# A change to a kernel

A Trainium2 kernel in raw Bass. Each change is traced through the code before it is run; then its result is given, and at the end why.

## The inputs

From the reference program:

~~~python
kernel_name = 'mk_gnn_resnorm_d1_gnn_r8_1e477b'
_drawn_inputs = setup_inputs
def setup_inputs(seed: int=0):
    np.random.seed(seed)
    _w = jnp.asarray
    def _rec_inputs():
        import jax
        import jax.numpy as jnp
        _gk = jax.random.key(seed)
        x = -8.776e-05 + 1 * jax.random.normal(jax.random.fold_in(_gk, 1), (1250, 512), jnp.float32)
        _s = jax.random.randint(jax.random.fold_in(_gk, 2), (10000,), 0, 1250, jnp.int32)
        _d = jax.random.randint(jax.random.fold_in(_gk, 3), (10000,), 0, 1250, jnp.int32)
        _loop = jnp.arange(1250, dtype=jnp.int32)
        src = jnp.concatenate([_s, _d, _loop])
        dst = jnp.concatenate([_d, _s, _loop])
        _o = jnp.argsort(dst, stable=True)
        src = src[_o]
        dst = dst[_o]
        return (x, src, dst)
    x, src, dst = _rec_inputs()
    def _L0_gnn_setup():
        import jax, jax.numpy as jnp
        import numpy as np
        N_NODES = 1250
        IN_F = 512
        OUT_F = 512
        N_EDGES = 20000
        GRID_SIZE = 5
        SPLINE_ORDER = 3
        ALPHA = 0.2
        def _grid():
            step = 2.0 / GRID_SIZE
            return jnp.arange(-SPLINE_ORDER, GRID_SIZE + SPLINE_ORDER + 1, dtype=jnp.float32) * step - 1.0
        def _b_splines(x, grid):
            x = x[..., None]
            bases = ((x >= grid[:-1]) & (x < grid[1:])).astype(x.dtype)
            for p in range(1, SPLINE_ORDER + 1):
                left = (x - grid[:-(p + 1)]) / (grid[p:-1] - grid[:-(p + 1)]) * bases[..., :-1]
                right = (grid[p + 1:] - x) / (grid[p + 1:] - grid[1:-p]) * bases[..., 1:]
                bases = left + right
            return bases
        key = jax.random.key(seed)
        k1, k2, k3, k4, k5, k6 = jax.random.split(key, 6)
        h = jax.random.normal(k1, (N_NODES, IN_F), dtype=jnp.float32)
        edge_index = jax.random.randint(k2, (2, N_EDGES), 0, N_NODES, dtype=jnp.int64)
        xav = float(np.sqrt(2.0 / (IN_F + OUT_F))) * 1.414
        W = jax.random.normal(k3, (IN_F, OUT_F), dtype=jnp.float32) * xav
        a = jax.random.normal(k4, (2 * OUT_F, 1), dtype=jnp.float32) * float(np.sqrt(2.0 / (2 * OUT_F + 1)))
        base_w = jax.random.normal(k5, (OUT_F, IN_F), dtype=jnp.float32) * xav
        n_coef = GRID_SIZE + SPLINE_ORDER
        spline_w = jax.random.normal(k6, (OUT_F, IN_F, n_coef), dtype=jnp.float32) * 0.1
        return {'h': h, 'W': W, 'a': a, 'base_w': base_w, 'spline_w': spline_w, 'edge_index': edge_index}
    _L0_gnn_all = _L0_gnn_setup()
    _L0_gnn_in = {k: v for k, v in _L0_gnn_all.items() if k in ('W', 'a', 'base_w', 'spline_w')}
    del _L0_gnn_all
    return {'x': x, 'src': src, 'dst': dst, 'L0_gnn_W': _L0_gnn_in['W'], 'L0_gnn_a': _L0_gnn_in['a'], 'L0_gnn_base_w': _L0_gnn_in['base_w'], 'L0_gnn_spline_w': _L0_gnn_in['spline_w']}
def setup_inputs(seed=0):
    import zlib
    import numpy as np
    out = dict(_drawn_inputs(seed))
    spreads = {}
    factors = {}
    for name, (base, spread) in spreads.items():
        noise = np.random.default_rng([zlib.crc32(name.encode()), seed]).standard_normal(out[name].shape)
        drawn = base * np.exp(spread * noise) if base else spread * noise
        out[name] = jnp.asarray(drawn.astype(out[name].dtype))
    for name, factor in factors.items():
        out[name] = (out[name] * factor).astype(out[name].dtype)
    return out
~~~

## The kernel

This version passes the check below. Parts that the changes do not touch are left out, as marked.

~~~python
import math
from contextlib import ExitStack
import concourse.bass as bass
from concourse import mybir
N = 1250
F = 512
NC = 168
NBLK = NC // 2
NCP = 176
NT = 10
RP = 1280
LASTP = N - 128 * (NT - 1)
DW = 50
ND = N // DW
CW = DW * NT
LW = 32
LND = RP // LW
MV = LW * NT
TB = 8
NB = NC // TB
# ... lines 21 to 28 stand in the diff
STEP, HALFWAY = 75.25, (NC - 1) / 2
def reach(t):
    return WIDE - (WIDE - NARROW) * ((t - HALFWAY) / HALFWAY) ** 2
def groups():
    found, b = [], 0
    while b < NB:
        n = 1 if b in SINGLE or b + 1 in SINGLE else 2
        found.append((b, n))
# ... lines 37 to 44 stand in the diff
    most = max(reach(t) + 1 for t in range(TB * b, TB * (b + n)))
    step = LANES if IN_LANES[g] else 2
    return step * math.ceil(most / step)
REACH = [reach_of(g) for g in GROUP_OF]
def middle(t):
    return MID + PER_BATCH * (t // TB) + PER_TILE * (t % TB)
def stretches(t):
    lo, hi = max(middle(t) - REACH[t // TB], 0), min(middle(t) + REACH[t // TB], ND * CW)
# ... lines 53 to 58 stand in the diff
HALF, NEXT, BEGUN = 512, 880, 500
ALU = mybir.AluOpType
ACT = mybir.ActivationFunctionType
AX = mybir.AxisListType
F32 = mybir.dt.float32
F16 = mybir.dt.float16
BF16 = mybir.dt.bfloat16
F32R = mybir.dt.float32r
# ... lines 67 to 78 stand in the diff
        def sb(name, shape, dt=F32):
            return ctx.enter_context(nc.sbuf_tensor(name, shape, dt))
        def sem(name):
            return ctx.enter_context(nc.semaphore(name))
        PS = ctx.enter_context(nc.psum_tensor("PS", [128, 8, 512], F32))
        ident = sb("ident", [128, 128])
        im = sb("im", [128, MV], F16)
        one_still = sb("one_still", [128, 1, 128], BF16)
        one_moving = sb("one_moving", [128, 1, MV], BF16)
        mk = sb("mk", [128, NCP, 2], F16)
# ... lines 89 to 95 stand in the diff
        lplace = sb("lplace", [128, LND, 2])
        r_size = sb("r_size", [1, 5], U16)
        tile_of = sb("tile_of", [128, 2])
        bound = sb("bound", [128, 2, 2])
# ... lines 100 to 107 left out
        half = sb("half", [128, 1])
        av = sb("av", [128, 4, 2])
        wa = sb("wa", [128, 4, 2])
        bias = sb("bias", [128, 2 * NP + 2])
        s_part = sb("s_part", [128, NT])
        tmax = sb("tmax", [128, NT])
        top = sb("top", [128, LW + 2])
        sm = sb("sm", [128, 3, NT])
        gentle = sb("gentle", [128, N])
        den = sb("den", [128, 2, NT])
        den0 = sb("den0", [128, 2])
        st = sb("st", [128, 5, 6])
        mv = sb("mv", [128, 5, 2])
        sd = sb("sd", [128, 5])
        nb = sb("nb", [128, 5])
        eps = sb("eps", [128, 1])
        arena = sb("arena", [128, 39 * SLOT // 4])
        base = nc.sbuf_base - 39 * SLOT
        def at(name, slot, shape, dt=F32, off=0):
            return nc.alloc_sbuf_tensor_at(name, shape, dt, offset=base + slot * SLOT + off)
        xh = at("xh", 0, [128, NT, F], F32R)
        trow = at("trow", 4, [128, RP])
        t_row = nc.dram_tensor("t_row", (2, RP), F32)
# ... lines 131 to 137 stand in the diff
        xl = at("xl", 15, [128, NT, F], F32R)
        xt = at("xt", 19, [128, 4, RP])
        ph = at("ph", 23, [128, 3, NT, 128], F32R)
# ... lines 141 to 145 left out
        ex = at("ex", 33, [128, 3, RP])
        wt = at("wt", 29, [128, 4, F])
        ei = at("ei", 31, [128, 2, NCP], I32)
        et = at("et", 31, [128, 2, NCP], I32, 1408)
# ... lines 150 to 166 stand in the diff
        left_key = at("left_key", 36, [128, NCP, 2], F32, 2816)
        NSR, NWS, NWR, NLR = 3, 3, 3, 3
# ... lines 169 to 179 left out
        s_edge, s_dn, s_w, s_xt, s_xh, s_xr, s_out = (sem(f"s_{n}") for n in (
            "edge", "dn", "w", "xt", "xh", "xr", "out"))
        s_xa = [sem(f"s_xa{i}") for i in range(2)]
        s_wr = [sem(f"s_wr{i}") for i in range(NWR)]
# ... lines 184 to 199 stand in the diff
                "rt", "war", "wa", "sr", "sc", "tb", "ct", "ovp", "t", "agg", "back", "unit", "tile"))
        units = [(g, h, q) for g in range(2) for h in range(2) for q in range(NP + 1)]
# ... lines 202 to 204 left out
        kept = [v for v in range(HU) if v not in RINGED]
        spl = [u for u in range(NU) if units[u][2]]
# ... lines 207 to 219 stand in the diff
        def taken(w):
            return next(k + 1 for k, (v, n) in enumerate(TAKEN) if v <= w < v + n)
        def within(v, lo, hi):
            return nc.s_assert_within(v, lo, hi, skip_runtime_bounds_check_because=CLAMPED)
        def loaded(e, table, lo, hi, least, most):
            _, v = nc.values_load_multi_w_load_instructions(
# ... lines 226 to 262 left out
        def parts(b, u):
# ... lines 264 to 268 left out
        def _(e):
# ... lines 270 to 326 left out
        def _(e):
            e.iota(im[:, :], [[1, MV]], base=-MV // 2, channel_multiplier=0,
                   allow_small_or_imprecise_dtypes=True).then_inc(s_setup, 1)
            e.iota(mid[:, :], [[PER_BATCH, NCP // TB], [PER_TILE, TB]], base=MID, channel_multiplier=0,
                   allow_small_or_imprecise_dtypes=True).then_inc(s_setup, 1)
            e.iota(tile_of[:, :], [[1, 2]], base=0, channel_multiplier=2,
# ... lines 333 to 340 stand in the diff
            e.affine_select(out=ident[:, :], in_=ident[:, :], compare_op=ALU.not_equal, fill=1.0, base=0,
                            pattern=[[-1, 128]], channel_multiplier=1).then_inc(s_setup, 1)
            e.memset(xh[:, NT - 1, :].bitcast(F32), 0.0).then_inc(s_setup, 1)
# ... lines 344 to 356 stand in the diff
                   allow_small_or_imprecise_dtypes=True).then_inc(s_setup, 1)
            e.iota(way[:, 1, :], [[1, 2]], base=1, channel_multiplier=2,
                   allow_small_or_imprecise_dtypes=True).then_inc(s_setup, 1)
            for p in range(NP):
                e.memset(bias[:, p:p + 1], 5.5 - (p + 2)).then_inc(s_setup, 1)
            for p in range(NP):
                e.memset(bias[:, NP + p:NP + p + 1], 0.5 ** 0.5 * (5.5 - (p + 2))).then_inc(s_setup, 1)
            e.memset(bias[:, 2 * NP:2 * NP + 1], 2.0 * (1 / 6) ** 0.5).then_inc(s_setup, 1)
            e.iota(lplace[:, :, :], [[MV, LND], [0, 2]], base=MV // 2, channel_multiplier=0,
                   allow_small_or_imprecise_dtypes=True).then_inc(s_setup, 1)
            for k in range(4):
                e.memset(limit[:, 1, k:k + 1], (-1.0, 1.0, -1.0, 1.0)[k])
# ... lines 369 to 378 stand in the diff
                            ).then_inc(s_xa[min(part, 1)], 16)
            e.dma_start(xl[0:LASTP, NT - 1, :], x[1152:N, :], accum_op=ALU.add).then_inc(s_xa[1], 16)
            for u in range(NU):
# ... lines 382 to 384 left out
                elif u == 0:
                    e.wait_ge(s_agg, 1)
                elif u == 2:
                    e.wait_ge(s_agg, NT)
# ... lines 389 to 406 stand in the diff
                    hit[g % 2][:, 0:k, 0:2 * m].rearrange("p k (m b) -> p k m b", b=2),
# ... lines 408 to 423 stand in the diff
                    .broadcast_to([128, k, m, 2]),
                    rk[:, TB * b:TB * b + k, :].unsqueeze(2).broadcast_to([128, k, m, 2]), ALU.is_equal).then_inc(s_row, 1)
# ... lines 426 to 432 stand in the diff
                    still8[g % RB][:, 0:k, :].bitcast(I32).rearrange("p k (m b) -> p k m b", b=q),
                    touch[g % 2][:, 0:k, :].unsqueeze(3).broadcast_to([128, k, m, q]),
                    row8[:, TB * b:TB * b + k, :].bitcast(I32).unsqueeze(2).broadcast_to([128, k, m, q]), ALU.mult
                    ).then_inc(s_head, 1)
# ... lines 437 to 444 stand in the diff
                    hit[g % 2][:, 0:k, 0:m].unsqueeze(3).broadcast_to([128, k, m, q]),
                    pat8[:, TB * b:TB * b + k, :].bitcast(I32).unsqueeze(2).broadcast_to([128, k, m, q]), ALU.mult).then_inc(s_mv, 1)
# ... lines 447 to 455 stand in the diff
            m.then_inc(s_reach, 1)
            e.memset(C[:, :, N:RP], 0).then_inc(s_reach, 1)
            e.memset(top[:, 0:LW], -BIG).then_inc(s_touch, 1)
            t = tile_of[0:NBLK, :]
            e.wait_ge(s_setup, SETUP["tile"])
            e.tensor_scalar(bend[0:NBLK, 0, :], t, -HALFWAY, None, ALU.add).then_inc(s_bound, 1)
            e.tensor_scalar(bound[0:NBLK, 0, :], t, STEP, MID - 0.875, ALU.mult, ALU.add).then_inc(s_bound, 1)
            e.tensor_scalar(bound[0:NBLK, 1, :], t, STEP, MID - 0.875 - NT, ALU.mult, ALU.add).then_inc(s_bound, 1)
            e.wait_ge(s_bound, 1)
            e.scalar_tensor_tensor(out=bend[0:NBLK, 1, :], in0=bend[0:NBLK, 0, :], scalar=(NARROW - WIDE) / HALFWAY ** 2,
                                   in1=bend[0:NBLK, 0, :], op0=ALU.mult, op1=ALU.mult).then_inc(s_bound, 1)
            e.wait_ge(s_bound, 4)
            e.scalar_tensor_tensor(out=bound[0:NBLK, 1, :], in0=bend[0:NBLK, 1, :], scalar=WIDE, in1=bound[0:NBLK, 1, :],
                                   op0=ALU.add, op1=ALU.add).then_inc(s_bound, 1)
            e.tensor_scalar(bend[0:NBLK, 1, :], bend[0:NBLK, 1, :], WIDE, None, ALU.add).then_inc(s_bound, 1)
            e.wait_ge(s_bound, 6)
            e.tensor_tensor(bound[0:NBLK, 0, :], bound[0:NBLK, 0, :], bend[0:NBLK, 1, :], ALU.subtract
                            ).then_inc(s_bound, 1)
            e.wait_ge(s_edge, 16)
            e.tensor_scalar(et[:, 0, :], ei[:, 0, :], 7, None, ALU.arith_shift_right).then_inc(s_bits, 1)
            e.tensor_scalar(et[:, 1, :], ei[:, 0, :], 127, None, ALU.bitwise_and).then_inc(s_bits, 1)
# ... lines 477 to 491 stand in the diff
                e.tensor_reduce(mm[0:NBLK, 1, :], dn[0:NBLK, :, :], AX.X, ALU.max).then_inc(s_tab, 1)
            def left_tiles():
                e.wait_ge(s_tab, 2)
                e.wait_ge(s_bound, 7)
                for v in range(2):
                    e.scalar_tensor_tensor(out=outside[0:NBLK, v, :], in0=mm[0:NBLK, v, :], scalar=float(NT),
                                           in1=bound[0:NBLK, v, :], op0=ALU.mult, op1=(ALU.is_lt, ALU.is_gt)[v]
                                           ).then_inc(s_tab, 1)
                e.tensor_scalar(block_of[0:NBLK, :, :], mm[0:NBLK, :, :], 5, None, ALU.arith_shift_right
                                ).then_inc(s_tab, 1)
            def left_any():
                e.wait_ge(s_tab, 4)
                e.tensor_tensor(outside[0:NBLK, 2, :], outside[0:NBLK, 0, :], outside[0:NBLK, 1, :], ALU.max
                                ).then_inc(s_tab, 1)
            def left_ends():
                f = outside[0:NBLK, 2, :]
                e.wait_ge(s_tab, 6)
                e.wait_ge(s_setup, SETUP["up"])
                e.tensor_tensor(ends[0:NBLK, 0:2, :], way[0:NBLK, :, :], f.unsqueeze(1).broadcast_to([NBLK, 2, 2]),
                                ALU.mult).then_inc(s_tab, 1)
                e.scalar_tensor_tensor(out=ends[0:NBLK, 2, :], in0=block_of[0:NBLK, 0, :], scalar=float(LND), in1=f,
                                       op0=ALU.subtract, op1=ALU.mult, reverse0=True).then_inc(s_tab, 1)
                e.scalar_tensor_tensor(out=ends[0:NBLK, 3, :], in0=block_of[0:NBLK, 1, :], scalar=1.0, in1=f,
                                       op0=ALU.add, op1=ALU.mult).then_inc(s_tab, 1)
            def most_of_tiles():
                e.wait_ge(s_rt, 1)
                e.tensor_reduce(most[:, :], PS[0:8, 7, 128:128 + NBLK], AX.X, ALU.max).then_inc(s_tab, 1)
            def most_of_halves():
                e.wait_ge(s_rt, 2)
                e.tensor_reduce(limit[:, 0, :], PS[0:1, 7, 256:264].rearrange("p (k j) -> p k j", j=2), AX.X, ALU.max
                                ).then_inc(s_tab, 1)
# ... lines 523 to 534 left out
            def left_numbers():
                e.wait_ge(s_tab, 15)
                ends_of = limit[:, 4, :].rearrange("p (k j) -> p k j", j=2)
                sizes = r_size[:, 0:4].rearrange("p (k j) -> p k j", j=2)
                e.tensor_copy(sizes[:, :, 0], ends_of[:, :, 0]).then_inc(s_tab, 1)
                e.tensor_tensor(sizes[:, :, 1], ends_of[:, :, 1], ends_of[:, :, 0], ALU.subtract).then_inc(s_tab, 1)
                e.tensor_tensor(turns[:, 1:2], after_block, first_block, ALU.subtract).then_inc(s_tab, 1)
# ... lines 542 to 545 left out
            def left_inside():
                e.wait_ge(s_sq, 1)
                e.wait_ge(s_reach, 2)
                e.tensor_tensor(left_in[:, :], left_sq[:, :], reach_col[:, :], ALU.is_lt).then_inc(s_left, 1)
            def left_keys():
                e.wait_ge(s_left, 1)
                e.scalar_tensor_tensor(out=left_key[:, :, :], in0=left_in[:, :].unsqueeze(2).broadcast_to([128, NCP, 2]),
                                       scalar=30000.0, in1=left_col[:, :].unsqueeze(2).broadcast_to([128, NCP, 2]),
                                       op0=ALU.mult, op1=ALU.add).then_inc(s_left, 1)
            e.wait_ge(s_lk, 1)
            e.wait_ge(s_setup, SETUP["im"])
# ... lines 557 to 606 stand in the diff
                            (0, NC), (1, NC + 1), (0, LND - 1), (1, LND), (1, LND * NC))))
            def greatest_of(j, d, k):
                return e.tensor_tensor_reduce(out=scrap[:, d], in0=trow[:, d], in1=Z[:, j, d], scale=1.0,
                                              scalar=-BIG, op0=ALU.subtract, op1=ALU.max, accum_out=top[:, k:k + 1])
            def bent(j, lo, hi):
                if j >= 3:
                    e.wait_ge(s_t, upto(j - 3, len(pieces(j - 3)) - 1))
                e.wait_ge(s_trow, 16)
                e.wait_ge(s_scol, 4)
# ... lines 616 to 619 left out
            with e.Fori(0, tiles) as j:
# ... lines 621 to 624 left out
                with e.Fori(within(n0, 0, LND * NC), within(n1, 1, LND * NC)) as n:
# ... lines 626 to 629 left out
                    e.tensor_tensor(one_still[:, :, :].rearrange("p k (m b) -> p k m b", b=2), places_of(1),
                                    lk[:, bass.ds(tile, 1), :].unsqueeze(2).broadcast_to([128, 1, 64, 2]), ALU.is_equal
                                    ).then_inc(s_ovs, 1)
                    e.wait_ge(s_ovk, n + 1)
                    e.tensor_tensor(one_moving[:, :, :].rearrange("p k (m b) -> p k m b", b=2),
                                    im[:, :].rearrange("p (m b) -> p m b", b=2).unsqueeze(1),
                                    kk[:, :, :].unsqueeze(2).broadcast_to([128, 1, MV // 2, 2]),
                                    ALU.is_equal).then_inc(s_ovm, 1)
                    e.wait_ge(s_trow, 16)
                    e.wait_ge(s_hole, taken(BY_EVACUATION - 1))
                    e.wait_ge(s_filled, (MARKED - BY_EVACUATION) // 2)
                    e.wait_ge(s_touch, n + 1)
                    greatest_of(0, slice(0, DW * MARKED), LW).then_inc(s_early, 1)
                    e.wait_ge(s_cnt, len(TAKEN))
                    marks(MARKED, ND, 0, NEAR).then_inc(s_near, 1)
                    bent(0, 0, HALF).then_inc(s_first, 1)
                    e.wait_ge(s_early, n + 1)
                    e.wait_ge(s_ovp, n + 1)
                    e.wait_ge(s_near, n + 1)
                    e.tensor_tensor(C[:, :, d], C[:, :, d], PS[:, 7, 0:MV].rearrange("p (b a) -> p a b", a=NT), ALU.add
                                    ).then_inc(s_ova, 1)
                    greatest_of(0, slice(DW * MARKED, N), LW + 1).then_inc(s_late, 1)
                    e.wait_ge(s_ova, n + 1)
                    e.wait_ge(s_late, n + 1)
# ... lines 654 to 678 left out
            def small(j):
# ... lines 680 to 692 left out
            def weigh(j, p=0):
                lo, hi = pieces(j)[p]
# ... lines 695 to 846 left out
        def _(e):
            e.wait_ge(s_bits, 2)
# ... lines 849 to 854 stand in the diff
                e.wait_ge(s_setup, SETUP["im"])
                e.wait_ge(s_mk, 1)
                e.copy(mk_by[:, :], mk[:, TB * b:TB * b + TB, 0]).then_inc(s_by_mk, 1)
                e.wait_ge(s_by_mk, 1)
                for part in range(2):
                    if part:
                        e.wait_ge(s_by, part)
                    for t in range(k):
                        m = e.activation(off[:, t, :], im[:, MV // 2 - h:MV // 2 + h], ACT.Abs,
# ... lines 864 to 870 stand in the diff
                e.wait_ge(s_sr, 1)
                e.copy(strow[0:98, 0, :], PS[0:98, 6, 0:384]).then_inc(s_srow, 1)
                e.mul(strow[0:98, 1, :], PS[0:98, 6, 0:384], SLOPE).then_inc(s_srow, 1)
            def evacuate_counts(w, n):
                ps = PS[:, w % 6:w % 6 + n, 0:CW].rearrange("p w (b a) -> p a w b", a=NT)
                c, z = (t[:, :, DW * w:DW * (w + n)].rearrange("p a (w b) -> p a w b", w=n) for t in (C, Z))
                e.wait_ge(s_ct, LAST_TILE[w + n - 1] + 1)
                e.copy(c, ps).then_inc(s_cnt, 1)
                if w >= BY_EVACUATION:
                    return
                if w == 0:
                    e.wait_ge(s_setup, SETUP["bigb"])
                e.activation(z, ps, ACT.Relu, bias=bias[:, 2 * NP + 1:2 * NP + 2], scale=-BIG).then_inc(s_hole, 1)
            def minus_x(k):
# ... lines 885 to 898 stand in the diff
                        evacuate_counts(w, n)
                if b == 2:
                    e.wait_ge(s_setup, SETUP["half"])
                    e.activation(left_sq[:, :], mk[:, :, 0], ACT.Square, bias=half[:, :]).then_inc(s_sq, 1)
# ... lines 903 to 909 stand in the diff
                              PS[:, 6 + k % 2, lo // 64:hi // 64].rearrange("p (j a) -> p j a", a=2)[:, :, 0], SLOPE - 1
                              ).then_inc(s_scol, 1)
            for k in range(len(NEGATIVE_AT), NT):
                minus_x(k)
            def grow(j, p=0):
                lo, hi = pieces(j)[p]
                b = ex[:, j % 3, lo:hi]
                if (j, p) != (0, 0):
                    e.wait_ge(s_z, upto(j, p) - 1)
# ... lines 919 to 1024 left out
        def _(e):
# ... lines 1026 to 1052 left out
            def st_rows(it):
                if it == 0:
                    e.wait_ge(s_wa, 1)
                    e.wait_ge(s_xt, 16)
                    e.wait_ge(s_setup, SETUP["xpad"])
                    e.matmul(PS[:, 6, 0:384], nought[:, 0:128], nought[:, 0:384], start=True, stop=True)
                for k, (lo, hi) in enumerate(TCH):
                    m = e.matmul(PS[32 * k:32 * k + 2, 6, 0:hi - lo], wa[:, it, :], xt0[:, it, lo:hi], start=(it == 0),
                                 stop=(it == 3))
                if it == 3:
                    m.then_inc(s_sr, 1)
            def s_column():
                e.wait_ge(s_srow, 2)
                e.wait_ge(s_tab, 11)
                for k, (lo, hi) in enumerate(TCH):
                    q = 32 * k
                    if k >= 2:
                        e.wait_ge(s_sc, k - 1)
                    for j in range(lo // 128, hi // 128):
# ... lines 1072 to 1118 stand in the diff
            with e.Fori(0, left) as n:
                e.wait_ge(s_ovm, n + 1)
                e.nop(nofuse=True)
                e.matmul(PS[:, 7, 0:MV], one_still[:, 0, :], one_moving[:, 0, :], start=True, stop=True
                         ).then_inc(s_ovp, 1)
            def turn(j, p=0):
                a, b = blocks(j, p)
                e.wait_ge(s_p, upto(j, p))
# ... lines 1127 to 1187 left out
            def product(u, ic, tl):
# ... lines 1189 to 1191 left out
                first = h == 0 and q == 0 and ic == 0
# ... lines 1193 to 1199 left out
                hi, lo = whole_parts(sh, u), whole_parts(sl, u)
# ... lines 1201 to 1255 left out
~~~

## The check

Each version is built for the chip and then run in the instruction-level simulator with its race detector on. The run must end, and the outputs must be finite and agree with the reference within bounds. A version can fail by a data race, a semaphore race, a deadlock, NaN or inf, wrong values, a read of memory that it has not written, or a refusal by the build. The simulator fills memory that was never written with NaN and refuses most reads of bytes that still belong to an earlier tile. The race detector takes semaphore waits and drains, with what follows from them, as order. Queue order serves between TensorE's matmuls and transposes, except in the row-tile case below; on another engine it does not order a compute instruction's write after an earlier compute instruction's read, whatever the distance. It also counts as data races, when nothing orders them, two engines on one PSUM bank and 32-partition quadrant, reads included; two matmuls from different row tiles of one tiling mode into one bank and quadrant; and two Pool instructions in which different Q7 cores both read or both write the same 16 partitions, the cores being counted from each operand's start partition. A wait on an engine's compute instruction covers its earlier compute instructions. Most reads of SBUF or PSUM bytes last written under another tensor's name are refused, padding included.

## Change 1, to the kernel above

~~~diff
--- before.py
+++ after.py
@@ -21,8 +21,9 @@
 NV = NC - 1
 NOWHERE = 1255
 RB = 4
-BY_SCALAR = 5
-SINGLE = (0, BY_SCALAR, NB - 3, NB - 2, NB - 1)
+BY_SCALAR = 6
+PLAIN = (0, 1)
+SINGLE = PLAIN + (BY_SCALAR, NB - 2, NB - 1)
 LANES = 8
 MID, PER_TILE, PER_BATCH = 45, 75, 602
 WIDE, NARROW = 158.0, 90.0
@@ -37,8 +38,9 @@
         b += n
     return found
 GROUPS = groups()
-IN_LANES = [b not in (0, BY_SCALAR) for b, _ in GROUPS]
 NG = len(GROUPS)
+IN_LANES = [b not in PLAIN + (BY_SCALAR,) for b, _ in GROUPS]
+ROWS_IN_LANES = [b > BY_SCALAR + 2 for b, _ in GROUPS]
 GROUP_OF = [g for g, (_, n) in enumerate(GROUPS) for _ in range(n)]
 def reach_of(g):
     b, n = GROUPS[g]
@@ -53,6 +55,15 @@
     return [(w, max(lo, CW * w), min(hi, CW * w + CW)) for w in range(lo // CW, (hi - 1) // CW + 1)]
 FIRST_TILE = [min(t for t in range(NV) if w in [p[0] for p in stretches(t)]) for w in range(ND)]
 LAST_TILE = [max(t for t in range(NV) if w in [p[0] for p in stretches(t)]) for w in range(ND)]
+FIRST_OF = [next(p[1] for p in stretches(FIRST_TILE[w]) if p[0] == w) for w in range(ND)]
+def reached(t, w):
+    return max((hi for u in range(t) for v, lo, hi in stretches(u) if v == w), default=CW * w)
+def parts_of(t):
+    parts = []
+    for w, lo, hi in stretches(t):
+        old = min(max(reached(t, w), lo), hi) if t > FIRST_TILE[w] else lo
+        parts += [(w, a, b) for a, b in ((lo, old), (old, hi)) if a < b]
+    return parts
 NP = 8
 RINGED = (3, 5, 7, 9, 11, 13)
 SLOT = 5120
@@ -67,12 +78,14 @@
 I32 = mybir.dt.int32
 U16 = mybir.dt.uint16
 F8 = mybir.dt.float8e4
+U8 = mybir.dt.uint8
+ONE_IN_8 = 0x38
 BIG = 1.0e30
 SLOPE = 0.2
 EPS = 1e-5
 CLAMPED = "the table of ranges is clamped on the chip before it is loaded"
 SETUP = {n: k + 1 for k, n in enumerate(
-    ["im", "mid", "tile", "im8", "lane", "nought", "id0", "ident", "rest", "xpad", "bigb", "wpad", "half", "eps", "down", "up"]
+    ["im", "mid", "tile", "im8", "nought", "id0", "ident", "rest", "xpad", "bigb", "wpad", "half", "eps", "down", "up"]
     + [f"bias{p}" for p in range(2 * NP + 1)] + ["lplace", "limits"])}
 def build(nc, x, xT, edges, dstN, WT, a2, baseT, splT, out):
     with ExitStack() as ctx:
@@ -89,7 +102,6 @@
         mk_by = sb("mk_by", [128, TB])
         off = sb("off", [128, TB // 2, 2 * REACH[BY_SCALAR]], F16)
         im8 = sb("im8", [128, MV // LANES], F16)
-        lane = sb("lane", [128, LANES], F16)
         lk = sb("lk", [128, NCP, 2], F16)
         kk = sb("kk", [128, 1, 2], F16)
         mm = sb("mm", [128, 2, 2], I32)
@@ -131,7 +143,8 @@
         C = at("C", 5, [128, NT, RP], U16)
         Z = at("Z", 10, [128, NT, RP], BF16)
         xt0 = at("xt0", 19, [128, 4, RP])
-        oh = [at(f"oh{k}", 23 + k, [128, TB, MV], BF16) for k in range(RB)]
+        oh = [at(f"oh{k}", 23 + k, [128, TB, MV], BF16) for k in range(len(PLAIN))]
+        oh_by = at("oh_by", 18, [128, TB, MV], BF16)
         oh8 = [at(f"oh8{k}", 23 + k, [128, 2 * TB, MV], F8) for k in range(RB)]
         still = [at(f"still{k}", slot, [128, 2 * TB, 128], BF16) for k, slot in enumerate((27, 28, 37, 38))]
         nought = at("nought", 28, [128, HALF], BF16, 4096)
@@ -150,17 +163,17 @@
         mid = at("mid", 31, [128, NCP], F32, 2816)
         dn = at("dn", 33, [128, 2, 128], I32)
         hit = [at(f"hit{k}", 34 + k, [128, 2 * TB, MV // LANES], F16) for k in range(2)]
-        pat8 = at("pat8", 34, [128, NCP, LANES], F8, 1280)
+        pat8 = at("pat8", 34, [128, NCP, LANES], U8, 1280)
         gk = at("gk", 35, [128, NCP, 2], F16, 1280)
         mi = at("mi", 31, [128, NCP], I32, 3520)
         ln = at("ln", 31, [128, NCP], I32, 4224)
         still8 = [at(f"still8{k}", slot, [128, 2 * TB, 128], F8) for k, slot in enumerate((27, 28, 37, 38))]
         touch = [at(f"touch{k}", 33, [128, 2 * TB, 128 // LANES], F16, 3264 + 512 * k) for k in range(2)]
-        row8 = at("row8", 34, [128, NCP, LANES], F8, 3392)
-        rk, rp = (at(f"r{k}", 35, [128, NCP, 2], F16, 2688 + 704 * k) for k in range(2))
+        row8 = at("row8", 34, [128, NCP, LANES], U8, 3392)
+        rk = at("rk", 35, [128, NCP, 2], F16, 2688)
         ri, rl = at("ri", 35, [128, NCP], I32, 4096), at("rl", 33, [128, NCP], I32, 2560)
         gi = at("gi", 34, [128, NCP], I32, 2688)
-        lp = at("lp", 35, [128, NCP, 2], F16, 1984)
+        gr = at("gr", 35, [128, NCP], I32, 1984)
         war = at("war", 33, [128, 128], F32, 2048)
         strow = at("strow", 32, [128, 2, 384])
         left_col, left_sq, left_in, reach_col = (at(f"left{k}", 36, [128, NCP], F32, 704 * k) for k in range(4))
@@ -184,16 +197,16 @@
         s_wh = [sem(f"s_wh{i}") for i in range(NWS)]
         s_tline = sem("s_tline")
         s_setup = sem("s_setup")
-        s_gk = sem("s_gk")
-        s_pat = sem("s_pat")
-        (s_reach, s_bits, s_col, s_mk, s_bound, s_left, s_tab, s_mi, s_ln, s_rl, s_hit, s_row, s_filled, s_mv, s_head, s_ovk, s_ovm, s_ovs, s_ova, s_ovz, s_marked, s_early, s_near, s_touch, s_first, s_next, s_begun, s_late, s_tmax, s_small, s_z, s_p, s_den, s_rden, s_plo,
+        s_table = sem("s_table")
+        s_row_key = sem("s_row_key")
+        (s_reach, s_bits, s_col, s_mk, s_bound, s_left, s_tab, s_mi, s_ln, s_rk, s_hit, s_row, s_filled, s_mv, s_head, s_ovk, s_ovm, s_ovs, s_ova, s_ovz, s_marked, s_early, s_near, s_touch, s_first, s_next, s_begun, s_late, s_tmax, s_small, s_z, s_p, s_den, s_rden, s_plo,
          s_a3, s_b3, s_spl, s_slo, s_wlo, s_res, s_bns, s_bna, s_rstd, s_nb, s_fin) = (
             sem(f"v_{n}") for n in (
-                "reach", "bits", "col", "mk", "bound", "left", "tab", "mi", "ln", "rl", "hit", "row", "filled", "mv", "head", "ovk", "ovm", "ovs", "ova", "ovz", "marked", "early", "near", "touch", "first", "next", "begun", "late", "tmax", "small", "z", "p", "den", "rden", "plo",
+                "reach", "bits", "col", "mk", "bound", "left", "tab", "mi", "ln", "rk", "hit", "row", "filled", "mv", "head", "ovk", "ovm", "ovs", "ova", "ovz", "marked", "early", "near", "touch", "first", "next", "begun", "late", "tmax", "small", "z", "p", "den", "rden", "plo",
                 "a3", "b3", "spl", "slo", "wlo", "res", "bns", "bna", "rstd", "nb", "fin"))
-        (s_lk, s_by_mk, s_off, s_by, s_sq, s_neg, s_war, s_wa, s_srow, s_trow, s_scol, s_cnt, s_hole, s_gentle, s_ex, s_phi, s_ya, s_ev, s_abs, s_q2, s_a2,
+        (s_lk, s_gk, s_by_mk, s_off, s_by, s_sq, s_neg, s_war, s_wa, s_srow, s_trow, s_scol, s_cnt, s_hole, s_gentle, s_ex, s_phi, s_ya, s_ev, s_abs, s_q2, s_a2,
          s_silu, s_shi, s_root, s_fina) = (sem(f"a_{n}") for n in (
-             "lk", "by_mk", "off", "by", "sq", "neg", "war", "wa", "srow", "trow", "scol", "cnt", "hole", "gentle", "ex", "phi", "ya", "ev", "abs", "q2", "a2",
+             "lk", "gk", "by_mk", "off", "by", "sq", "neg", "war", "wa", "srow", "trow", "scol", "cnt", "hole", "gentle", "ex", "phi", "ya", "ev", "abs", "q2", "a2",
              "silu", "shi", "root", "fina"))
         (s_rt, s_war_p, s_wa_p, s_sr, s_sc, s_tb, s_ct, s_ovp, s_t, s_agg, s_back, s_unit, s_tile) = (
             sem(f"t_{n}") for n in (
@@ -207,13 +220,12 @@
         sq6, sq2 = (1 / 6) ** 0.5, 0.5 ** 0.5
         GR = (5 * 128, N - 5 * 128)
         TCH = ((0, 384), (384, 768), (768, 1024), (1024, RP))
-        LOADS_AT = NB - 3
-        NEGATIVE_AT = {10 + k: k for k in range(NT - 1)}
+        LOADS_AT = NG - 2
+        NEGATIVE_AT = {11 + k: k for k in range(NT - 3)}
         ADDED = (0, 4, NT - 3)
         TAKEN = [(w, 2) for w in range(0, 22, 2)] + [(22, 1), (23, 1), (24, 1)]
         MARKED, NEAR, BY_EVACUATION = 20, 2, 8
-        MARKS_AT = {7: (8,), 8: (10, 12), 9: (14,), 10: (16,), 11: (18,)}
-        WARM_AT = range(11, NB - 2)
+        MARKS_AT = {8: (8,), 9: (10, 12), 10: (14,), 11: (16,), 12: (18,)}
         TABLE = 19
         def done(b):
             return min(TB * b + TB, NV)
@@ -333,8 +345,6 @@
                    allow_small_or_imprecise_dtypes=True).then_inc(s_setup, 1)
             e.iota(im8[:, :], [[LANES, MV // LANES]], base=-MV // 2, channel_multiplier=0,
                    allow_small_or_imprecise_dtypes=True).then_inc(s_setup, 1)
-            e.iota(lane[:, :], [[1, LANES]], base=0, channel_multiplier=0,
-                   allow_small_or_imprecise_dtypes=True).then_inc(s_setup, 1)
             e.memset(nought[:, :], 0.0).then_inc(s_setup, 1)
             e.memset(ident[:, :], 0.0).then_inc(s_setup, 1)
             e.wait_ge(s_setup, SETUP["id0"])
@@ -344,13 +354,12 @@
             e.memset(xt0[:, :, N:RP], 0.0).then_inc(s_setup, 1)
             e.memset(bias[:, 2 * NP + 1:2 * NP + 2], BIG).then_inc(s_setup, 1)
             e.memset(ex[:, 0:3, N:RP], 0.0).then_inc(s_setup, 1)
-            e.wait_ge(s_rl, 2)
-            e.wait_ge(s_ln, 1)
-            e.tensor_copy(gk[:, :, :], gi[:, :].unsqueeze(2).broadcast_to([128, NCP, 2])).then_inc(s_gk, 1)
+            def lane_bytes(table, key):
+                for k in range(LANES):
+                    m = e.tensor_scalar(table[:, :, k], key, float(k), float(ONE_IN_8), ALU.is_equal, ALU.mult)
+                m.then_inc(s_table, 1)
             e.wait_ge(s_ln, 2)
-            e.tensor_copy(lp[:, :, :], ln[:, :].unsqueeze(2).broadcast_to([128, NCP, 2])).then_inc(s_gk, 1)
-            e.tensor_copy(rk[:, :, :], ri[:, :].unsqueeze(2).broadcast_to([128, NCP, 2])).then_inc(s_gk, 1)
-            e.tensor_copy(rp[:, :, :], rl[:, :].unsqueeze(2).broadcast_to([128, NCP, 2])).then_inc(s_gk, 1)
+            lane_bytes(pat8, ln[:, :])
             e.memset(half[:, :], 0.5).then_inc(s_setup, 1)
             e.memset(eps[:, :], EPS).then_inc(s_setup, 1)
             e.iota(way[:, 0, :], [[-1, 2]], base=NC, channel_multiplier=-2,
@@ -369,10 +378,14 @@
                 e.memset(limit[:, 2, k:k + 1], (float(NC), 0.0, float(LND), 0.0)[k])
                 m = e.memset(limit[:, 3, k:k + 1], (0.0, NC + 1.0, -1.0, float(LND))[k])
             m.then_inc(s_setup, 1)
+            e.wait_ge(s_rk, 1)
+            e.tensor_copy(rk[:, :, :], gr[:, :].unsqueeze(2).broadcast_to([128, NCP, 2])).then_inc(s_row_key, 1)
             e.wait_ge(s_w, 32)
             e.wait_ge(s_setup, SETUP["rest"])
             e.dma_start(xh[:, 0:NT - 1, :], x[0:1152, :].rearrange("(w p) i -> p w i", p=128)).then_inc(s_xh, 16)
             e.dma_start(xh[0:LASTP, NT - 1, :], x[1152:N, :]).then_inc(s_xh, 16)
+            e.wait_ge(s_rk, 2)
+            lane_bytes(row8, rl[:, :])
             for part, (lo, hi) in enumerate(zip(ADDED, ADDED[1:] + (NT - 1,))):
                 e.wait_ge(s_neg, NT if hi == NT - 1 else hi)
                 e.dma_start(xl[:, lo:hi, :], x[128 * lo:128 * hi, :].rearrange("(w p) i -> p w i", p=128), accum_op=ALU.add
@@ -389,18 +402,19 @@
                 e.dma_start(wh[u % NWS][:, :, :], w_source(u)).then_inc(s_wh[u % NWS], 16)
         @block.vector
         def _(e):
-            def moving():
-                h = REACH[0]
-                e.wait_ge(s_mk, 1)
+            def moving(g):
+                b, h = GROUPS[g][0], REACH[GROUPS[g][0]]
+                if g == 0:
+                    e.wait_ge(s_mk, 1)
                 e.tensor_tensor(
-                    oh[0][:, :, 0:2 * h].rearrange("p k (m b) -> p k m b", b=2),
+                    oh[g][:, :, 0:2 * h].rearrange("p k (m b) -> p k m b", b=2),
                     im[:, MV // 2 - h:MV // 2 + h].rearrange("p (m b) -> p m b", b=2).unsqueeze(1)
                     .broadcast_to([128, TB, h, 2]),
-                    mk[:, 0:TB, :].unsqueeze(2).broadcast_to([128, TB, h, 2]), ALU.is_equal).then_inc(s_mv, 1)
+                    mk[:, TB * b:TB * b + TB, :].unsqueeze(2).broadcast_to([128, TB, h, 2]), ALU.is_equal).then_inc(s_mv, 1)
             def hits(g):
                 b, n = GROUPS[g]
                 k, m = TB * n, REACH[b] // LANES
-                if g == 1:
+                if g == len(PLAIN):
                     e.wait_ge(s_gk, 1)
                     e.wait_ge(s_setup, SETUP["im8"])
                 e.tensor_tensor(
@@ -408,16 +422,11 @@
                     im8[:, MV // 2 // LANES - m:MV // 2 // LANES + m].rearrange("p (m b) -> p m b", b=2).unsqueeze(1)
                     .broadcast_to([128, k, m, 2]),
                     gk[:, TB * b:TB * b + k, :].unsqueeze(2).broadcast_to([128, k, m, 2]), ALU.is_equal).then_inc(s_hit, 1)
-            def lane_table(table, key):
-                e.wait_ge(s_setup, SETUP["lane"])
-                e.tensor_tensor(table[:, :, :].rearrange("p k (m b) -> p k m b", b=2),
-                                lane[:, :].rearrange("p (m b) -> p m b", b=2).unsqueeze(1)
-                                .broadcast_to([128, NCP, LANES // 2, 2]),
-                                key[:, :, :].unsqueeze(2).broadcast_to([128, NCP, LANES // 2, 2]), ALU.is_equal,
-                                saturate=False).then_inc(s_pat, 1)
             def touches(g):
                 b, n = GROUPS[g]
                 k, m = TB * n, 64 // LANES
+                if sum(ROWS_IN_LANES[0:g + 1]) == 1:
+                    e.wait_ge(s_row_key, 1)
                 e.tensor_tensor(
                     touch[g % 2][:, 0:k, :].rearrange("p k (m b) -> p k m b", b=2),
                     im8[:, MV // 2 // LANES:MV // 2 // LANES + 2 * m].rearrange("p (m b) -> p m b", b=2).unsqueeze(1)
@@ -426,7 +435,9 @@
             def rows_in_lanes(g):
                 b, n = GROUPS[g]
                 k, m, q = TB * n, 128 // LANES, LANES // 4
-                e.wait_ge(s_row, g)
+                e.wait_ge(s_row, sum(ROWS_IN_LANES[0:g + 1]))
+                if sum(ROWS_IN_LANES[0:g + 1]) == 1:
+                    e.wait_ge(s_table, 2)
                 if g >= RB:
                     e.wait_ge(s_ct, done(sum(GROUPS[g - RB]) - 1))
                 e.tensor_tensor(
@@ -437,8 +448,8 @@
             def lanes(g):
                 b, n = GROUPS[g]
                 k, m, q = TB * n, 2 * REACH[b] // LANES, LANES // 4
-                if g == 1:
-                    e.wait_ge(s_pat, 2)
+                if g == len(PLAIN):
+                    e.wait_ge(s_table, 1)
                 e.wait_ge(s_hit, sum(IN_LANES[0:g + 1]))
                 e.tensor_tensor(
                     oh8[g % RB][:, 0:k, 0:LANES * m].bitcast(I32).rearrange("p k (m b) -> p k m b", b=q),
@@ -447,9 +458,11 @@
             def places_of(k):
                 return im[:, MV // 2:MV // 2 + 128].rearrange("p (m b) -> p m b", b=2).unsqueeze(1).broadcast_to(
                     [128, k, 64, 2])
-            def one_hot_still():
-                e.tensor_tensor(still[0][:, 0:TB, :].rearrange("p k (m b) -> p k m b", b=2), places_of(TB),
-                                lk[:, 0:TB, :].unsqueeze(2).broadcast_to([128, TB, 64, 2]), ALU.is_equal
+            def one_hot_still(g):
+                b, n = GROUPS[g]
+                k = TB * n
+                e.tensor_tensor(still[g % RB][:, 0:k, :].rearrange("p k (m b) -> p k m b", b=2), places_of(k),
+                                lk[:, TB * b:TB * b + k, :].unsqueeze(2).broadcast_to([128, k, 64, 2]), ALU.is_equal
                                 ).then_inc(s_head, 1)
             for b in range(NCP // TB):
                 m = e.memset(reach_col[:, TB * b:TB * b + TB], float(REACH[b] ** 2) if b < NB else 0.0)
@@ -477,15 +490,15 @@
             e.wait_ge(s_bits, 1)
             e.scalar_tensor_tensor(out=left_col[:, :], in0=ei[:, 1, :], scalar=float(NT), in1=et[:, 0, :],
                                    op0=ALU.mult, op1=ALU.add).then_inc(s_col, 1)
-            e.wait_ge(s_bits, 2)
-            e.tensor_scalar(ri[:, :], et[:, 1, :], 128 - LANES, None, ALU.bitwise_and).then_inc(s_rl, 1)
-            e.tensor_scalar(rl[:, :], et[:, 1, :], LANES - 1, None, ALU.bitwise_and).then_inc(s_rl, 1)
             e.wait_ge(s_setup, SETUP["mid"])
             e.wait_ge(s_col, 1)
             e.tensor_tensor(mi[:, :], left_col[:, :], mid[:, :], ALU.subtract).then_inc(s_mi, 1)
             e.wait_ge(s_mi, 1)
             e.tensor_scalar(gi[:, :], mi[:, :], -LANES, None, ALU.bitwise_and).then_inc(s_ln, 1)
             e.tensor_scalar(ln[:, :], mi[:, :], LANES - 1, None, ALU.bitwise_and).then_inc(s_ln, 1)
+            e.wait_ge(s_bits, 2)
+            e.tensor_scalar(gr[:, :], et[:, 1, :], 128 - LANES, None, ALU.bitwise_and).then_inc(s_rk, 1)
+            e.tensor_scalar(rl[:, :], et[:, 1, :], LANES - 1, None, ALU.bitwise_and).then_inc(s_rk, 1)
             def least_and_most():
                 e.wait_ge(s_dn, 16)
                 e.tensor_reduce(mm[0:NBLK, 0, :], dn[0:NBLK, :, :], AX.X, ALU.min).then_inc(s_tab, 1)
@@ -557,50 +570,48 @@
             def marks(w0, w1, j0=0, j1=NT):
                 d = slice(DW * w0, DW * w1)
                 return e.tensor_scalar(Z[:, j0:j1, d], C[:, j0:j1, d], 0.0, BIG, ALU.is_equal, ALU.mult)
-            one_hot_still()
-            moving()
-            for g in range(1, NG):
-                if g == 1:
-                    e.wait_ge(s_gk, 3)
+            e.wait_ge(s_lk, 1)
+            e.wait_ge(s_setup, SETUP["im"])
+            for g in range(NG):
                 if IN_LANES[g]:
                     hits(g)
+                if g == 4:
+                    left_any()
+                if g == 5:
+                    left_inside()
+                if g == 7:
+                    most_of_tiles()
+                if g == 9:
+                    most_of_halves()
+                if g == 10:
+                    left_numbers()
+                for w in MARKS_AT.get(g, ()):
+                    e.wait_ge(s_cnt, taken(w + 1))
+                    marks(w, w + 2).then_inc(s_filled, 1)
+                if ROWS_IN_LANES[g]:
+                    touches(g)
+                    rows_in_lanes(g)
+                else:
+                    one_hot_still(g)
                 if g == 3:
-                    left_any()
+                    left_tiles()
                 if g == 4:
-                    left_inside()
-                if g == 6:
-                    most_of_tiles()
-                if g == 8:
-                    most_of_halves()
+                    left_ends()
+                if g == 5:
+                    left_keys()
                 if g == 9:
-                    left_numbers()
-                touches(g)
-                if g == 1:
-                    e.wait_ge(s_gk, 4)
-                    lane_table(row8, rp)
-                    lane_table(pat8, lp)
-                    e.wait_ge(s_pat, 1)
-                rows_in_lanes(g)
-                if g == 2:
-                    left_tiles()
-                if g == 3:
-                    left_ends()
-                if g == 4:
-                    left_keys()
-                if g == 8:
                     left_none()
-                if g == 9:
+                if g == 10:
                     left_table()
                 if IN_LANES[g]:
                     lanes(g)
-                if g == 1:
+                elif g < len(PLAIN):
+                    moving(g)
+                if g == 2:
                     least_and_most()
-                for w in MARKS_AT.get(g, ()):
-                    e.wait_ge(s_cnt, taken(w + 1))
-                    marks(w, w + 2).then_inc(s_filled, 1)
-                if g == 8:
+                if g == 9:
                     left_limits()
-                if GROUPS[g][0] == LOADS_AT:
+                if g == LOADS_AT:
                     e.wait_ge(s_tab, TABLE)
                     first, tiles, first_win, many, left = (
                         within(v, *ends) for v, ends in zip(loaded(e, r_size, 0, 5, 0, LND * NC), (
@@ -849,6 +860,8 @@
             e.copy(lk[:, :, :], et[:, 1, :].unsqueeze(2).broadcast_to([128, NCP, 2])).then_inc(s_lk, 1)
             e.wait_ge(s_mi, 1)
             e.copy(mk[:, :, :], mi[:, :].unsqueeze(2).broadcast_to([128, NCP, 2])).then_inc(s_mk, 1)
+            e.wait_ge(s_ln, 1)
+            e.copy(gk[:, :, :], gi[:, :].unsqueeze(2).broadcast_to([128, NCP, 2])).then_inc(s_gk, 1)
             def moving_by_scalar():
                 h, b = REACH[BY_SCALAR], BY_SCALAR
                 k = TB // 2
@@ -864,7 +877,7 @@
                                          bias=mk_by[:, part * k + t:part * k + t + 1], scale=-1.0)
                     m.then_inc(s_off, 1)
                     e.wait_ge(s_off, part + 1)
-                    e.activation(oh[GROUP_OF[b] % RB][:, part * k:part * k + k, 0:2 * h], off[:, :, :], ACT.Relu, bias=1.0,
+                    e.activation(oh_by[:, part * k:part * k + k, 0:2 * h], off[:, :, :], ACT.Relu, bias=1.0,
                                  scale=-1.0).then_inc(s_by, 1)
             moving_by_scalar()
             def st_rows():
@@ -885,14 +898,14 @@
                 e.wait_ge(s_xh, 32)
                 e.mul(xl[:, k, :], xh[:, k, :].bitcast(F32), -1.0).then_inc(s_neg, 1)
             for b in range(NB):
-                if b == 3:
+                if b == 4:
                     e.wait_ge(s_war_p, 1)
                     e.copy(war[0:98, :], PS[0:98, 6, 0:128]).then_inc(s_war, 1)
-                if b == 5:
+                if b == 6:
                     e.wait_ge(s_wa_p, 4)
                     e.copy(wa[:, :, :].rearrange("p (a b) c -> p a b c", b=2),
                            PS[:, 6:8, 0:4].rearrange("p b (a c) -> p a b c", c=2)).then_inc(s_wa, 1)
-                if b == 10:
+                if b == 11:
                     st_rows()
                 for w, n in TAKEN:
                     if LAST_TILE[w + n - 1] // TB == b:
@@ -903,7 +916,7 @@
                 if b in NEGATIVE_AT:
                     k = NEGATIVE_AT[b]
                     minus_x(k)
-                if b == 15:
+                if b == 17:
                     e.wait_ge(s_sc, 4)
                     for k, (lo, hi) in enumerate(TCH):
                         e.mul(s_part[:, lo // 128:hi // 128],
@@ -1072,47 +1085,42 @@
                         m = e.transpose(PS[:, 6 + k % 2, 2 * j:2 * j + 2],
                                         strow[q:q + 2, 0, 128 * j - lo:128 * j - lo + 128], ident[q:q + 2, q:q + 2])
                     m.then_inc(s_sc, 1)
-            def cleared(w):
-                e.matmul(PS[:, w % 6, 0:CW], nought[:, 0:128], nought[:, 0:CW], start=True, stop=False)
             def keep_warm(n):
                 for k in range(n):
                     e.matmul(PS[:, 6, 0:CW], nought[:, 0:128], nought[:, 0:CW], start=True, stop=True)
             e.wait_ge(s_setup, SETUP["nought"])
-            for w in range(6):
-                cleared(w)
+            keep_warm(14)
             for g, (b, n) in enumerate(GROUPS):
                 if b == BY_SCALAR:
                     e.wait_ge(s_by, 2)
                 else:
                     e.wait_ge(s_mv, g + 1 - (b > BY_SCALAR))
                 e.wait_ge(s_head, g + 1)
-                moved, held = (oh8 if IN_LANES[g] else oh)[g % RB], (still8 if g else still)[g % RB]
+                moved = oh8[g % RB] if IN_LANES[g] else oh_by if b == BY_SCALAR else oh[g]
+                held = (still8 if ROWS_IN_LANES[g] else still)[g % RB]
                 for t in range(TB * b, done(b + n - 1)):
                     k, o = t - TB * b, middle(t) - REACH[b]
-                    for w, lo, hi in stretches(t):
-                        if w >= 6 and t == FIRST_TILE[w]:
+                    for w, lo, hi in parts_of(t):
+                        if w >= 6 and lo == FIRST_OF[w] and t == FIRST_TILE[w]:
                             e.wait_ge(s_hole if w - 6 < BY_EVACUATION else s_cnt, taken(w - 6))
-                            cleared(w)
-                        m = e.matmul(PS[:, w % 6, lo - CW * w:hi - CW * w], held[:, k, :],
-                                     moved[:, k, lo - o:hi - o], start=False, stop=(t == LAST_TILE[w]))
+                        m = e.matmul(PS[:, w % 6, lo - CW * w:hi - CW * w], held[:, k, :], moved[:, k, lo - o:hi - o],
+                                     start=(t == FIRST_TILE[w]), stop=(t == LAST_TILE[w]))
                     m.then_inc(s_ct, 1)
-                if b in WARM_AT:
-                    e.matmul(PS[:, w % 6, 0:CW], nought[:, 0:128], nought[:, 0:CW], start=False, stop=False)
                 if g in (1, 2):
                     w_times_a(2 * g - 2)
                     w_times_a(2 * g - 1)
                 if g == 3:
                     wa_column()
-                if g == 4:
+                if g == 5:
                     ends_along()
-                if g in (4, 5):
-                    st_rows(2 * g - 8)
-                    st_rows(2 * g - 7)
-                if g == 6:
+                if g in (5, 6):
+                    st_rows(2 * g - 10)
+                    st_rows(2 * g - 9)
+                if g == 7:
                     most_along()
-                if g == 8:
+                if g == 9:
                     s_column()
-                if b == LOADS_AT:
+                if g == LOADS_AT:
                     e.wait_ge(s_tab, TABLE)
                     left = loaded(e, r_size, 4, 5, 1, LND * NC)[0]
             e.wait_ge(s_scol, 4)
~~~

### Trace

1. The diff in order.
 - BY_SCALAR moves from 5 to 6; PLAIN = (0, 1); SINGLE = (0, 1, 6, 19, 20). IN_LANES is redefined and ROWS_IN_LANES is new.
 - FIRST_OF, reached and parts_of split the PSUM stretches.
 - U8 and ONE_IN_8 = 0x38 are added; "lane" leaves SETUP and SBUF.
 - oh shrinks to two buffers (slots 23, 24); oh_by is placed at slot 18; pat8 and row8 become U8; gr replaces lp; rp goes.
 - Semaphores: s_table, s_row_key and s_rk come in, s_gk moves to Scalar, s_pat and s_rl go.
 - NEGATIVE_AT, MARKS_AT and LOADS_AT change, and WARM_AT goes.
 - Pool builds pat8 and row8 by lane_bytes, and rk.
 - Vector: moving(g), hits, touches, rows_in_lanes, lanes and one_hot_still(g) change, and so does the group loop.
 - Scalar makes gk, writes oh_by, and shifts its b tests.
 - TensorE: cleared(w) is removed, start=(t == FIRST_TILE[w]) is used, and keep_warm(14) goes first.

2. Groups by hand, with NB = 168/8 = 21. (b, n): g0 (0,1), g1 (1,1), g2 (2,2), g3 (4,2), g4 (6,1), g5 (7,2), g6 (9,2), g7 (11,2), g8 (13,2), g9 (15,2), g10 (17,2), g11 (19,1), g12 (20,1). NG = 13 and LOADS_AT = 11. IN_LANES is false for g0, g1, g4. ROWS_IN_LANES is b > 8, true from g6 on. So one_hot_still runs for g0 to g5, and bf16 still buffers serve those six groups.

3. PSUM without cleared. Can columns be read unwritten, or be accumulated onto stale data? Tile 0 spans from 0. Adjacent middles differ by 75 or 77 and reaches are at least 90, so ranges overlap. The first tile of window w therefore begins at CW*w. It yields one part with start=True, which by the Trainium skill's PSUM page clears the bits of the whole bank over the written quadrants. Later parts are either wholly old (add) or wholly new (overwrite). The last tile, 166, has middle 12535, above 12500, so the end is covered. For w >= 6 the wait precedes the start. keep_warm writes bank 6 only, after SETUP["nought"]. This closes.

4. Byte tables. 0x38 is 1.0 in float8e4 with bias 7. lane_bytes writes 56 where the key equals k, for k = 0..7, so all 8 bytes of each entry are written under pat8's and row8's own names. One byte per 8 is nonzero, so each int32 word has one 0x38 byte and multiplying by 1.0 or 0.0 in fp32 is exact. pat8 occupies 1280..2688 of slot 34, gi 2688..3392, row8 3392..4800, clear of hit[0] (0..1280). gr is 1984..2688 of slot 35, between gk and rk. The first lanes(2) waits s_table 1 and g6 waits s_table 2. Pool waits s_ln 2 and s_rk 2 before its reads. This closes.

5. oh_by at slot 18. xl covers slots 15 to 18, and slot 18 begins 15360 bytes in, which is the middle of tile 7. minus_x(7), (8) and (9) run after Scalar's b loop, whose evacuations wait on s_ct far beyond tile 55. The matmuls on oh_by are finished by then, and the accumulating DMAs wait on s_neg. NEGATIVE_AT's k = 0..6 stay below slot 18. This closes.

6. Waits that could lock. At g8 Vector waits for s_cnt to cover windows 8 and 9, whose last tile is about 68, while TensorE needs only groups up to g7 to get there. At g12, w = 18 needs about tile 134, inside g10. Scalar's b == 4 copy needs w_times_a at g2, and b == 11 needs st_rows at g5 and g6. No cycle appears in these.

7. Reuse of still. TensorE uses `held = (still8 if ROWS_IN_LANES[g] else still)[g % RB]`, so g0 reads still[0] and g1 reads still[1]. Vector at g4 runs one_hot_still(4), which writes `still[g % RB]` = still[0]; g5 writes still[1]. In rows_in_lanes the recycling guard is
 `if g >= RB: e.wait_ge(s_ct, done(sum(GROUPS[g - RB]) - 1))`.
 one_hot_still has no such line: its body is b, n, k and the tensor_tensor. Before the change it ran for group 0 only, and every g >= 1 went through rows_in_lanes.

8. Does some other Vector wait before the g4 write cover the group 0 matmuls (s_ct >= 8)? Walking the printed lines:
 - g0 waits s_lk and SETUP["im"] and writes still[0], then waits s_mk and writes oh[0].
 - g1 writes still[1] and oh[1].
 - g2 waits s_gk (Scalar, after s_ln), SETUP["im8"], s_table 1 (Pool) and its own s_hit; then s_dn.
 - g3 waits its own s_hit; left_tiles waits s_tab 2 and s_bound 7, both Vector's.
 - g4 is not in lanes, so no hits. left_any waits s_tab 4, incremented by Vector. MARKS_AT starts at 8.
 Scalar's lk, mk and gk copies come before its moving_by_scalar and do not wait on TensorE. Pool's way to the first s_table depends on s_ln and set-up only. So nothing orders the group 0 matmul reads of still[0] before Vector's overwrite of it.

9. Sizes make it a true overlap: g0 reads still[0][:, 0:8, :], and g4 (n = 1, k = 8) writes that same [0:8] range of slot 27. A wait in the other direction exists, since TensorE waits s_head 5 before group 4; that orders the new read, not the old one.

10. Group 5, briefly. left_inside waits s_sq 1, set by Scalar after evacuating windows 0 and 1, whose last tile is about 14. That covers group 0 and most of group 1. Tile 15 reads still[1] and oh[1] and is not covered, while g5 rewrites still[1] and lanes(5) writes oh8[1] in slot 24 over oh[1]. From g6 on the s_ct guard is back.

11. Weighing. PSUM starts, byte tables, the slot 18 placement and the waits hold. The unguarded overwrite of still[0] at g4 is a write after another engine's read with no semaphore path. It is present on every schedule from the detector's viewpoint, whether or not TensorE happens to be ahead, and precedes any value comparison. The forecast is a data race in SBUF.

Verdict before the run: it fails with a data race (chance of passing: 6 in 100).

### Result

The version failed with a data race.

~~~text
RaceCondition: Single-core race (core 0)
WRITE(still0_61) without proper synchronization with prior op READ(still0_61) which is PE instruction #15, but this WRITE is only synchronized with PE instructions through #0.
Prior Instruction I-1991 :  PE Matmult wait:S[v_head]>=1 out=[dt.float32@PS_set:[[4096, 128], [1, 147]]] in=[dt.bfloat16@oh0_54_set+57:[[2560, 128], [1, 147]], dt.bfloat16@still0_61_set:[[2048, 128], [1, 128]]] start_tensor_calc=True stop_tensor_calc=False tile_size=(128, 128) tile_position=(0, 0)  update:S[t_ct]++1
Current Instruction I-498 : DVE TensorTensor out=[dt.bfloat16@still0_61_set:[[2048, 128], [1, 1024]]] in=[dt.float16@im_set+160:[[320, 128], [0, 8], [1, 128]], dt.float16@lk_set+96:[[352, 128], [2, 8], [0, 64], [1, 2]]] op=AluOpType.is_equal  update:S[v_head]++1
~~~

## Trying a fix

Steps 7 to 10 found it. PE instruction #15 reads `still0_61` and `oh0_54` in group 0. The DVE write has `lk_set+96`, hence TB * b = 48, b = 6: group 4. `one_hot_still` lacks the `s_ct` guard of `rows_in_lanes`; groups 4 and 5 need it there, covering `lanes(5)` over `oh[1]` too.

~~~diff
--- before.py
+++ after.py
@@ -462,4 +462,6 @@
                 b, n = GROUPS[g]
                 k = TB * n
+                if g >= RB:
+                    e.wait_ge(s_ct, done(sum(GROUPS[g - RB]) - 1))
                 e.tensor_tensor(still[g % RB][:, 0:k, :].rearrange("p k (m b) -> p k m b", b=2), places_of(k),
                                 lk[:, TB * b:TB * b + k, :].unsqueeze(2).broadcast_to([128, k, 64, 2]), ALU.is_equal
~~~

Group 4 now waits for `s_ct` 8 and group 5 for 16, the last reads of `still[0]` and `still[1]`; the second wait also precedes `lanes(5)` over `oh[1]`. TensorE reaches both counts with `s_head` and `s_mv` at 2, both already given, so no cycle forms. `hits(5)` after `lanes(3)` is covered by the `s_tab` 6 wait in `left_ends`. The main risk is a second fault in the new tables, PSUM starts or left-out lines; none is visible. Chance of passing: 82 in 100.

The patched version failed with a data race.

~~~text
RaceCondition: Single-core race (core 0)
WRITE(scrap_71) without proper synchronization with prior op READ(strow_97) which is PE instruction #407, but this WRITE is only synchronized with PE instructions through #402.
Prior Instruction I-2432 :  PE Matmult out=[dt.float32@PS_set+3076:[[4096, 128], [1, 2]]] in=[dt.float32@ident_set:[[128, 2], [1, 2]], dt.float32@strow_97_set+256:[[768, 2], [1, 128]]] start_tensor_calc=True stop_tensor_calc=True is_transpose=True tile_size=(32, 128) tile_position=(0, 0)  update:S[t_sc]++1
[cut]
~~~

### A second try, on top of the first

The `still` race is gone; another fault that it hid shows. PE #407 reads `strow_97_set+256`: with output column 4 of bank 6, it is the j = 2 transpose of `s_column`, k = 0. A `scrap` write, likely over slot 32 since its placement is left out, is ordered only after PE #402. The message is cut before the writer, likely the first `greatest_of(0, ...)`, which precedes `bent` and its `s_scol` 4. Vector's newest TensorE order comes from marks(18): `s_cnt` covers window 19, whose last tile is about 134, in blocks 15 and 16, group 9. Change 1 put `s_column` after that group; before, it followed group 8, with tile 134 in group 9. Calling it after group 8 again restores the order for every later `scrap` write, where a wait in the loop would serve one.

~~~diff
--- before.py
+++ after.py
@@ -1121,5 +1121,5 @@
                 if g == 7:
                     most_along()
-                if g == 9:
+                if g == 8:
                     s_column()
                 if g == LOADS_AT:
~~~

The transposes now precede tile 134, so the marks(18) wait covers them. TensorE waits after group 8 for `s_tab` 11, which Vector gives early in its group 9, needing TensorE only through group 7 there; `s_srow` 2 needs `st_rows` of group 6. No cycle appears, and banks 6 and 7 keep their guards. The risk is a third fault among left-out lines, or a wrong guess at the cut writer. Chance of passing: 80 in 100.

The patched version passed the check.

The run confirms the two patches together; the patched version was not run on a chip. The move cures the `scrap` race, though the order is again a by-product of the marks(18) wait and not of a wait on the transposes themselves. It gives up the change's later place for `s_column`: group 9's matmuls now wait for its `s_tab` 11 and `s_srow` 2. The writer was a guess at the cut message, and slot 32 a guess at left-out lines. "where a wait in the loop would serve one" is false: a wait before the first `scrap` write orders the later ones too.

## Why change 1 failed

The deciding rule is the check's: a write on another engine after a TensorE read needs a wait that implies the read is over. Before the change, groups from 1 on went through `rows_in_lanes`, whose guard is `if g >= RB: e.wait_ge(s_ct, ...)`.

The second fault falls under the same rule, with one addition: a wait on an engine's compute instruction covers, of that engine's compute instructions, only that one and those before it. The order of `strow`'s reads before the `scrap` write was a by-product of a count wait. The change moved the `s_column` call from after group 8 to after group 9, and group 9, now batches 15 and 16, holds tile 134, which this wait counts. Calling it before that tile restores the order.

The Trainium skill's page "Trainium Architecture — The Big Picture" says engines run in parallel and unsynchronised access to the same memory is a real hazard. A chip could therefore feed matmuls overwritten one-hots, or transposes an overwritten `strow`; whether it would on a given run is not known.

The trace in hindsight. The forecast was right, by the right cause: step 7 found the missing guard and step 8 showed that no other wait stands in for it.

Step 4 is false in "each int32 word has one 0x38 byte": an entry is two words, and only one of them holds the byte while the other is zero. The product stays exact.

Step 6 is false in "inside g10": window 19's last tile is 134, in batch 16, which belongs to g9 (tiles 120 to 135). No cycle follows, but this is the slip behind which the second race lay: step 6 looked for locks only, and no step asked what still ordered the reads of `strow`. Step 11's "the waits hold" is therefore too wide.

Step 10's second race, still[1] and oh[1] at group 5, is real from the code but was not reported. The patched version lacks it, since the new wait asks for 16.

To carry over. When a change makes a helper that served only the first group write a ring of buffers for later groups, check that its path has the wait on the consumer's count that the other writer of the ring carries, or another wait that implies that the old reads are over. When it also regroups the work or moves a call, recheck each read that was ordered only because it stood before an instruction that some wait counts.
